# A change to a kernel

A Trainium2 kernel in raw Bass. Each change is traced through the code before it is run; then its result is given, and at the end why.

## The inputs

From the reference program:

~~~python
kernel_name = 'mk_adaln_d1_jaxref_r8_2c10f5'
~~~

The reference program's inputs, by name, type and shape:

~~~text
L0_attn_hidden_states: float32 [16, 256, 128]
L0_attn_Wq: float32 [256, 128]
L0_attn_Wk: float32 [256, 128]
L0_attn_Wv: float32 [128, 128]
L0_attn_Wo: float32 [128, 128]
L0_ffn_Ws: float32 [128, 8]
L0_ffn_bs: float32 [8]
L0_ffn_W1: float32 [8, 128, 512]
L0_ffn_b1: float32 [8, 512]
L0_ffn_W2: float32 [8, 512, 128]
L0_ffn_b2: float32 [8, 128]
L0_c: float32 [16, 128]
L0_wmod: float32 [128, 768]
~~~

## The kernel

This version passes the check below. Parts that the changes do not touch are left out, as marked.

~~~python
import concourse.bass as bass
from concourse import mybir
from contextlib import ExitStack
def adaln_block_kernel(
    nc: bass.Bass,
    x: bass.AP,
    wqk: bass.AP,
    wv: bass.AP,
    wo: bass.AP,
    ws: bass.AP,
    bs: bass.AP,
    w1: bass.AP,
# ... lines 13 to 18 left out
):
    fp32 = mybir.dt.float32
    bf16 = mybir.dt.bfloat16
    i32 = mybir.dt.int32
# ... lines 23 to 26 left out
    P = 128
    NTOK, D = x.shape
    NB = c.shape[0]
    SEQ = NTOK // NB
    NT = NTOK // P
# ... lines 32 to 38 stand in the diff
    BK = 64
    NE = ws.shape[1]
# ... lines 41 to 45 left out
    EPS_DEN = 2e-12
    ROW = 2 * D + NE
# ... lines 48 to 56 stand in the diff
    rows = nc.dram_tensor("token_rows", (NTOK, ROW), fp32).ap()
    modrow = nc.dram_tensor("mod_rows", (3, NB * D), fp32).ap()
    ctx = ExitStack()
    with ctx:
        def sb(name, shape, dt):
            return ctx.enter_context(nc.sbuf_tensor(name, shape, dt))
        def sem(name):
            return ctx.enter_context(nc.semaphore(name))
# ... lines 65 to 69 left out
        wqk_sb = sb("wqk_sb", [P, 4, P], fp32)
        wv_sb = sb("wv_sb", [P, 2, PAIRS * HD], fp32)
        wo_sb = sb("wo_sb", [P, D], fp32)
        ident = sb("ident", [P, P], fp32)
        ones_f = sb("ones_f", [P, P], fp32)
        mask = sb("mask", [P, 2, BK], fp32)
# ... lines 76 to 84 left out
        vare1 = sb("vare1", [P, NT], fp32)
# ... lines 86 to 98 stand in the diff
            at = taken[0]
            taken[0] += n * D
            v = area_f[0:NB, at:at + n * D]
# ... lines 102 to 117 left out
        x_t = [area_f[:, at + n * CAP:at + (n + 1) * CAP] for n in range(2)]
        at += 2 * CAP
        o_b = area_f[:, at:at + CT * D].rearrange("p (j d) -> p j d", j=CT)
        w1_sb = xall[:, :, :].rearrange("p t d -> p (t d)").rearrange("p (e f) -> p e f", e=NE)
# ... lines 122 to 128 stand in the diff
        rec = sb("rec", [P, 16, 2], fp32)
        y_tok = sb("y_tok", [P, 2, D], fp32)
        y_d = sb("y_d", [P, SEQ], fp32)
# ... lines 132 to 155 left out
        base = sb("base", [P, 2], i32)
# ... lines 157 to 166 left out
        after = sb("after", [P, P], bf16)
# ... lines 168 to 172 left out
        first = sb("first", [P, 4], fp32)
# ... lines 174 to 176 left out
        tok_i = sb("tok_i", [P, NE, CT], i32)
# ... lines 178 to 184 stand in the diff
        s_wf = sem("ffn_weights_loaded")
        s_c = sem("cond_loaded")
        s_k0 = sem("consts_zeroed")
        s_const = sem("consts_ready")
# ... lines 189 to 193 left out
        s_gbk = sem("gb_kept")
# ... lines 195 to 199 left out
        s_xn1 = sem("xn1_ready")
# ... lines 201 to 218 stand in the diff
        s_yt = sem("y_t_ready")
# ... lines 220 to 241 left out
        s_cb = sem("routing_consts_ready")
# ... lines 243 to 252 left out
        s_rep = [sem(f"probs_repeated_{n}") for n in ("first", "second")]
# ... lines 254 to 283 left out
        s_sc = sem("scattered")
        NX = 4
        def wait(eng, s, v):
            if isinstance(v, int) and v <= 0:
                return
# ... lines 289 to 297 stand in the diff
            eng.sem_inc(s_turn, 1)
        block = ctx.enter_context(nc.Block())
        @block.sync
        def _(eng):
# ... lines 302 to 308 left out
            eng.dma_start(wqk_sb[:, :, :], wqk.rearrange("p (g m) -> p g m", g=4)).then_inc(s_wa, 16)
# ... lines 310 to 312 left out
            eng.dma_start(bs_sb[:, :], bs.unsqueeze(0).broadcast_to([P, NE])).then_inc(s_wa, 16)
            eng.wait_ge(s_x, 16)
            for n in range(1, NX):
                t0 = UT + (n - 1) * (NT - UT) // (NX - 1)
                t1 = UT + n * (NT - UT) // (NX - 1)
                eng.dma_start(xall[:, t0:t1, :], xv[:, t0:t1, :]).then_inc(s_x, 16)
# ... lines 319 to 322 left out
            eng.wait_ge(s_modst, 48)
# ... lines 324 to 336 stand in the diff
                              x1[bb][:, :, :]).then_inc(s_x1o[bb], 16)
            def store_h2(v, bb):
# ... lines 339 to 363 stand in the diff
                store_h2(UNITS - 1, bb)
            eng.wait_ge(s_x1, 2 * UNITS + 1)
            eng.dma_start(w1_sb, w1.rearrange("e p f -> p e f")).then_inc(s_wf, 16)
            eng.wait_ge(s_h2, 2 * UNITS)
# ... lines 368 to 372 left out
        @block.gpsimd
# ... lines 374 to 379 stand in the diff
            nc.gpsimd.memset(half_neg[:, :], -0.5)
            for p in range(2):
# ... lines 382 to 396 stand in the diff
                          b2.rearrange("e d -> (e d)").unsqueeze(0).broadcast_to([P, NE * D])).then_inc(s_bias, 16)
            def routing_constants():
# ... lines 399 to 404 left out
                nc.gpsimd.memset(pick_t[:, :, P - 1:P], 1.0).then_inc(s_cb, 1)
                eng.wait_ge(s_cb, 1)
                nc.gpsimd.affine_select(out=own2[:, :, :, :], in_=own2[:, :, :, :], compare_op=ALU.is_ge, fill=0.0,
                                        base=0, pattern=[[-NE * NC, 2], [-NC, NE], [0, NC]], channel_multiplier=1)
                nc.gpsimd.affine_select(out=blk32[:, :], in_=blk32[:, :], compare_op=ALU.is_ge, fill=0.0, base=0,
                                        pattern=[[-32, 4], [0, 32]], channel_multiplier=1)
                nc.gpsimd.affine_select(out=upto[:, :], in_=upto[:, :], compare_op=ALU.is_ge, fill=0.0, base=0,
                                        pattern=[[1, P]], channel_multiplier=-1)
                nc.gpsimd.affine_select(out=after[:, :], in_=after[:, :], compare_op=ALU.is_gt, fill=0.0, base=0,
                                        pattern=[[-1, P]], channel_multiplier=1)
                nc.gpsimd.affine_select(out=sel[:, :], in_=sel[:, :], compare_op=ALU.not_equal, fill=1.0, base=0,
                                        pattern=[[-NC, NE]], channel_multiplier=1)
# ... lines 417 to 420 left out
                nc.gpsimd.affine_select(out=own2[:, :, :, :], in_=own2[:, :, :, :], compare_op=ALU.is_ge, fill=0.0,
                                        base=NC - 1, pattern=[[NE * NC, 2], [NC, NE], [0, NC]], channel_multiplier=-1)
                nc.gpsimd.affine_select(out=blk32[:, :], in_=blk32[:, :], compare_op=ALU.is_ge, fill=0.0, base=31,
                                        pattern=[[32, 4], [0, 32]], channel_multiplier=-1)
# ... lines 425 to 429 left out
                nc.gpsimd.tensor_tensor(fold[:, :], ident[:, 0:P // 2], ident[:, P // 2:P], ALU.add).then_inc(s_ci, 1)
                eng.wait_ge(s_ci, 3)
                nc.gpsimd.tensor_scalar(fold_s[:, :], fold[:, :], -0.5, None, ALU.mult)
                nc.gpsimd.affine_select(out=before32[:, :], in_=blk32[:, :], compare_op=ALU.is_gt, fill=0.0, base=0,
                                        pattern=[[1, P]], channel_multiplier=-1).then_inc(s_cb, 1)
            def rstd(n, s_mo, s_ve, s_rs, mom, vare, rs):
# ... lines 436 to 438 left out
                nc.gpsimd.tensor_scalar(vare, mom[:, :, 1], EPS_LN, None, ALU.add).then_inc(s_ve, 1)
                eng.wait_ge(s_ve, n + 1)
                nc.gpsimd.tensor_tensor(rs, vare, half_neg[:, 0:cols], ALU.pow).then_inc(s_rs, 1)
            def rstd1_of(n):
                t0, t1 = (0, UT) if n == 0 else (UT, NT)
# ... lines 444 to 453 stand in the diff
                t0 = v * UT + 2 * bb
                nc.gpsimd.tensor_tensor(x1[bb][:, :, :], gated[:, :, :], xall[:, bass.ds(t0, 2), :], ALU.add)\
                    .then_inc(s_x1, 1)
            def modulate2(v, bb):
                eng.wait_ge(s_h2o[bb], 16 * v + 16)
                n = 2 * v + bb
                eng.wait_ge(s_xn2, n + 1)
                b = v * 2 + bb
                nc.gpsimd.tensor_tensor(h2c[:, :, :], xn2[:, :, :],
                                        cb_sb[:, bass.ds(b, 1), :].broadcast_to([P, 2, D]), ALU.mult).then_inc(s_h2c, 1)
                eng.wait_ge(s_h2c, n + 2)
# ... lines 465 to 472 stand in the diff
            routing_constants()
            eng.wait_ge(s_bc, 48)
# ... lines 475 to 495 stand in the diff
                rstd2_of(UNITS - 1, bb)
                modulate2(UNITS - 1, bb)
            eng.wait_ge(s_gbk, 1)
            eng.dma_start(rows[:, D:2 * D].rearrange("(b n) d -> b n d", b=NB),
                          gb_mod[:, :].unsqueeze(1).broadcast_to([NB, SEQ, D])).then_inc(s_gbrow, 16)
# ... lines 501 to 508 left out
            def scatter(e):
                eng.wait_ge(s_o, e + 1)
                if e:
                    eng.wait_ge(s_sc, 16 * CT * e)
                for j in range(CT):
                    eng.indirect_dma_start(out=out[:, :],
                                           out_offset=bass.IndirectOffsetOnAxis(ap=idx[:, e, j:j + 1].bitcast(u32), axis=0),
                                           in_=o_sb[e % 2][:, j, :], in_offset=None, compute_op=ALU.add)\
                       .then_inc(s_sc, 16)
            for bb in range(2):
                eng.wait_ge(s_x1o[bb], 16 * UNITS + 16)
                eng.wait_ge(s_h2o[bb], 16 * UNITS + 16)
# ... lines 521 to 528 left out
            eng.wait_ge(s_sc, 16 * CT * NE)
        @block.scalar
# ... lines 531 to 544 stand in the diff
                    b = u * 2 + bb
                    k = nc.scalar.activation(h_t[:, bb * SEQ:(bb + 1) * SEQ], ps[:, B_FR, bb * SEQ:(bb + 1) * SEQ],
                                             ACT.Identity, scale=ca_t[:, bass.ds(b, 1)], bias=sa_t[:, bass.ds(b, 1)])
                k.then_inc(s_ht, 1)
# ... lines 549 to 565 stand in the diff
            def h2_copy(v, bb):
                eng.wait_ge(s_h2p, 2 * v + bb + 1)
# ... lines 568 to 599 stand in the diff
            for bb in range(2):
                h2_copy(UNITS - 1, bb)
            eng.wait_ge(s_cb, 2)
# ... lines 603 to 605 left out
            nc.scalar.activation(pr_rep[:, NT // 2:NT, :, :],
                                 pr[:, :, NT // 2:NT].rearrange("p e t -> p t e").unsqueeze(3)
                                 .broadcast_to([P, NT // 2, NE, NC]), ACT.Copy).then_inc(s_rep[1], 1)
            nc.scalar.activation(pr_te[:, :, :].rearrange("p t e -> p e t"), pr[:, :, :], ACT.Copy).then_inc(s_pte, 1)
            for n in range(2, 4):
                eng.wait_ge(s_ptp, n + 1)
                nc.scalar.activation(p_all[:, 512 * n:512 * n + 512], ps[:, n, :], ACT.Copy).then_inc(s_pall, 1)
# ... lines 613 to 629 left out
        def _(eng):
# ... lines 631 to 636 left out
            nc.vector.tensor_tensor(c_silu[:, :], c_sb[:, :], c_sig[:, :], ALU.mult).then_inc(s_mod[3], 1)
# ... lines 638 to 646 left out
            def normalise1(u):
                eng.wait_ge(s_rs1, 1 if isinstance(u, int) and u == 0 else 2)
                wait(eng, s_htp, u)
                for t in range(UT):
                    k = nc.vector.tensor_scalar(xn1[:, t, :],
                                                xall[:, bass.ds(u * UT + t, 1), :].rearrange("p o d -> p (o d)"),
# ... lines 653 to 680 stand in the diff
                nc.vector.tensor_copy(csum[:, 1:4], ps[:, B_PV, SEQ:SEQ + 3]).then_inc(s_cs, 1)
                eng.wait_ge(s_cs, Q + 1)
                nc.vector.tensor_tensor(y_t[:, bb, qd, :].rearrange("p (i q) -> p i q", i=4),
                                        ps[:, B_PV, 0:SEQ].rearrange("p (i q) -> p i q", i=4),
                                        csum[:, :].unsqueeze(2).broadcast_to([P, 4, BK]), ALU.add).then_inc(s_yt, 1)
            def y_norm(v, bb):
# ... lines 687 to 698 left out
            def gate(v, bb):
                eng.wait_ge(s_at, 2 * v + bb + 1)
                eng.wait_ge(s_x1, 2 * v + bb + 1)
                nc.vector.tensor_tensor(gated[:, :, :], ps[:, B_PO, SEQ:2 * SEQ].rearrange("p (t d) -> p t d", t=2),
                                        ga_sb[:, bass.ds(v * 2 + bb, 1), :].broadcast_to([P, 2, D]), ALU.mult)\
                    .then_inc(s_ga, 1)
            def moments2(v, bb):
                n = 2 * v + bb
                eng.wait_ge(s_x1, n + 2)
                for t in range(2):
                    k = nc.vector.bn_stats(stats2[:, t, :], x1[bb][:, t, :])
                k.then_inc(s_st2, 1)
                eng.wait_ge(s_st2, n + 1)
                alone(eng)
                for t in range(2):
                    k = nc.vector.bn_aggr(mom2[:, t, :], stats2[:, t, :])
                k.then_inc(s_mo2, 1)
            def normalise2(v, bb):
                n = 2 * v + bb
                eng.wait_ge(s_rs2, n + 1)
                eng.wait_ge(s_h2c, n + 1)
                for t in range(2):
                    k = nc.vector.tensor_scalar(xn2[:, t, :], x1[bb][:, t, :], mom2[:, t, 0:1], rstd2[:, t:t + 1],
                                                ALU.subtract, ALU.mult)
                k.then_inc(s_xn2, 1)
            def logits(v, bb):
                eng.wait_ge(s_lgp, 2 * v + bb + 1)
# ... lines 726 to 731 stand in the diff
            nc.vector.tensor_copy(mask[BK:P, :, :], mask[0:BK, :, :])
# ... lines 733 to 749 left out
            nc.vector.scalar_tensor_tensor(g_mag[:, :, :], g, -1.0, g, ALU.mult, ALU.max).then_inc(s_mod[8], 1)
# ... lines 751 to 753 left out
            nc.vector.scalar_tensor_tensor(modout[:, 0:4:3, :], g_sign[:, :, :], 1.0, g_mag[:, :, :],
# ... lines 755 to 793 stand in the diff
                k = nc.vector.tensor_scalar(digits[:, n:n + 1], part_i[:, :], NC - 1, shift, ALU.bitwise_and,
# ... lines 795 to 800 stand in the diff
            y_norm(v, 1)
            moments2(v, 0)
            gate(v, 1)
# ... lines 804 to 813 left out
            eng.wait_ge(s_lg, 2 * UNITS + 1)
# ... lines 815 to 898 left out
            for e in range(NE):
# ... lines 900 to 904 left out
                nc.vector.tensor_tensor(o_b[:, :, :], ps[:, 4 + e % 2, :].rearrange("p (j d) -> p j d", j=CT),
                                        b2_sb[:, e:e + 1, :].broadcast_to([P, CT, D]), ALU.add).then_inc(s_ob, 1)
                eng.wait_ge(s_ob, e + 1)
                if e >= 2:
                    eng.wait_ge(s_sc, 16 * CT * (e - 1))
# ... lines 910 to 916 left out
        def _(eng):
            mm = nc.tensor.matmul
# ... lines 919 to 966 stand in the diff
                               v_bd[par][:, 4 * bb + j, 4 * qd + cc, :], blocks[j][:, cc, :],
                               start=(j == 0), stop=(j == 3), skip_group_check=True)
                k.then_inc(s_pv, 1)
            def to_y_token(v, bb):
                eng.wait_ge(s_yt, 4 * v + 3 + bb)
                eng.wait_ge(s_lg, 2 * v + 1)
                if bb:
                    eng.wait_ge(s_ga, 2 * v + 1)
                for t in range(2):
                    for qd in range(2):
                        k = tr(ps[:, B_PO, (2 * t + qd) * P:(2 * t + qd + 1) * P], y_t[:, bb, qd, t * P:(t + 1) * P],
                               ident[:, :])
                k.then_inc(s_ya, 1)
            def to_y_d(v, bb):
                eng.wait_ge(s_yn, 2 * v + bb + 1)
                for t in range(2):
                    k = tr(ps[:, B_PO, t * P:(t + 1) * P], y_tok[:, t, :], ident[:, :])
                k.then_inc(s_ydp, 1)
            def project_out(v, bb):
                eng.wait_ge(s_yd, 2 * v + bb + 1)
                for t in range(2):
                    k = mm(ps[:, B_PO, SEQ + t * P:SEQ + (t + 1) * P], y_d[:, t * P:(t + 1) * P], wo_sb[:, :],
                           start=True, stop=True)
                k.then_inc(s_at, 1)
            def to_h2_t(v, bb, ga_count):
                eng.wait_ge(s_h2, 2 * v + bb + 1)
                eng.wait_ge(s_ga, ga_count)
                if bb:
                    eng.wait_ge(s_lg, 2 * v + 2)
                for t in range(2):
                    k = tr(ps[:, B_PO, t * P:(t + 1) * P], h2[bb][:, t, :], ident[:, :])
                k.then_inc(s_h2p, 1)
            def route(v, bb):
                eng.wait_ge(s_h2t, 2 * v + bb + 1)
                for t in range(2):
                    k = mm(ps[:, B_PO, SEQ + t * NE:SEQ + (t + 1) * NE], h2_t[:, t * P:(t + 1) * P], ws_sb[:, :],
                           start=True, stop=True)
                k.then_inc(s_lgp, 1)
            eng.wait_ge(s_const, 1)
            eng.wait_ge(s_mod[3], 1)
            tr(ps[:, 0, 0:NB], c_silu[:, :], ident[0:NB, 0:NB]).then_inc(s_mod[4], 1)
            eng.wait_ge(s_mod[5], 1)
            eng.wait_ge(s_mod[10], 16)
            mm(ps[:, 3, 0:NB], wmod_sb[:, D:2 * D], c_t[:, :], start=True, stop=True)
            mm(ps[:, 3, NB:2 * NB], wmod_sb[:, 0:D], c_t[:, :], start=True, stop=True)
            mm(ps[0:NB, 1, :], c_t[:, :], wmod_sb[:, 0:512], start=True, stop=True)
# ... lines 1013 to 1063 stand in the diff
                to_y_d(v, bb)
                project_out(v, bb)
# ... lines 1066 to 1076 left out
            eng.wait_ge(s_cb, 2)
            for n in range(len(SHIFTS)):
                last = n == len(SHIFTS) - 1
# ... lines 1080 to 1119 left out
            for e in range(NE):
# ... lines 1121 to 1134 left out
                for j in range(CT):
                    for k in range(FC):
                        last = mm(ps[:, 4 + e % 2, j * P:(j + 1) * P], g_sb[:, k, j * P:(j + 1) * P], w2_sb[:, e, k, :],
                                  start=(k == 0), stop=(k == FC - 1))
                last.then_inc(s_op, 1)
def kernel(L0_attn_hidden_states, L0_attn_Wq, L0_attn_Wk, L0_attn_Wv, L0_attn_Wo, L0_ffn_Ws, L0_ffn_bs, L0_ffn_W1,
# ... lines 1141 to 1144 left out
    from concourse.bass_utils import run_bass_kernel_spmd
# ... lines 1146 to 1152 stand in the diff
    b1 = a(L0_ffn_b1).reshape(ne, f // p, p).transpose(2, 0, 1).reshape(p, ne * (f // p))
    ins = {
        "x": a(L0_attn_hidden_states).reshape(nb * seq, d), "wqk": wqk, "wv": wv, "wo": a(L0_attn_Wo).T,
# ... lines 1156 to 1168 left out
~~~

## The check

Each version is built for the chip and then run in the instruction-level simulator with its race detector on. The run must end, and the outputs must be finite and agree with the reference within bounds. A version can fail by a data race, a semaphore race, a deadlock, NaN or inf, wrong values, a read of memory that it has not written, or a refusal by the build. The simulator fills memory that was never written with NaN and refuses most reads of bytes that still belong to an earlier tile.

## Change 1, to the kernel above

~~~diff
--- before.py
+++ after.py
@@ -32,7 +32,6 @@
     HD = 8
     PAIRS = D // HD // 2
     FD = 16
-    SECT = 6
     UT = 4
     UTOK = UT * P
     UNITS = NT // UT
@@ -48,9 +47,6 @@
     NC = 8
     NACT = 1024
     SHIFTS = [27, 24, 21, 18, 15, 12, 9, 6, 3, 0]
-    QPART = [0, 0, 0, 1, 1, 2]
-    KPART = [0, 1, 2, 0, 1, 0]
-    PARTS = [QPART, KPART, QPART, KPART]
     COL0, COL3, COL1 = 0, 256, 320
     WH = 260
     W2 = 132
@@ -86,13 +82,12 @@
         rstd1 = sb("rstd1", [P, NT], fp32)
         xn1 = sb("xn1", [P, UT, D], fp32)
         h_t = sb("h_t", [P, UTOK], fp32)
-        part = [[sb(f"part{b}{n}", [P, UTOK], bf16) for n in range(3)] for b in range(2)]
-        resid = [sb(f"resid{b}", [P, UTOK], fp32) for b in range(2)]
         area = sb("area", [P, 4, 16, UTOK], bf16)
-        qs = [area[0:SECT * FD, 2 * p, :, :] for p in range(2)]
-        ks = [area[0:SECT * FD, 2 * p + 1, :, :] for p in range(2)]
         area_f = area[:, :, :, :].rearrange("p a h t -> p (a h t)").bitcast(fp32)
         HALF = 2 * 16 * UTOK // 2
+        q_sb = [[area_f[:, (2 * p + g) * UTOK:(2 * p + g + 1) * UTOK] for g in range(2)] for p in range(2)]
+        k_bd = [[area_f[:, 4 * UTOK + (2 * p + g) * 2 * UTOK:4 * UTOK + (2 * p + g + 1) * 2 * UTOK]
+                 .rearrange("p (b a k) -> p b a k", b=UTOK // BK, a=2) for g in range(2)] for p in range(2)]
         wmod_sb = area_f[:, HALF:HALF + 6 * D]
         taken = [HALF + 6 * D]
         def small(n):
@@ -122,7 +117,10 @@
         w2_sb = modb[:, 0:2, :, :].rearrange("p a b d -> p (a b d)").rearrange("p (e k d) -> p e k d", e=NE, k=FC)
         v_bd = [sb(f"v_bd{p}", [P, UTOK // BK, PAIRS, 32], fp32) for p in range(2)]
         wgt = [sb(f"wgt{p}", [P, 4, 2, WH], fp32) for p in range(2)]
-        wgt2 = [sb(f"wgt2{p}", [P, 4, W2], fp32) for p in range(2)]
+        wgt2 = [sb(f"wgt2{p}", [P, 4, 2, W2], fp32) for p in range(2)]
+        head_i = sb("head_i", [P, 1], i32)
+        head_odd = sb("head_odd", [P, 1], i32)
+        head_m = sb("head_m", [P, 2], fp32)
         csum = sb("csum", [P, 4], fp32)
         y_t = sb("y_t", [P, 2, 2, SEQ], fp32)
         den = sb("den", [P, 16, 2], fp32)
@@ -178,7 +176,7 @@
         idx = sb("idx", [P, NE, CT], i32)
         o_sb = [sb(f"o_sb{n}", [P, CT, D], fp32) for n in range(2)]
         ps = ctx.enter_context(nc.psum_tensor("ps", [P, 8, 512], fp32))
-        B_S2, B_PV, B_FR, B_PO = 4, 5, 6, 7
+        B_F2, B_PV, B_FR, B_PO = 4, 5, 6, 7
         SLOT_BANK = [6, 0, 1, 2, 3, 7, 4, 5]
         s_x = sem("x_loaded")
         s_wa = sem("attention_weights_loaded")
@@ -201,18 +199,15 @@
         s_htp = sem("h_t_psum")
         s_ht = sem("h_t_ready")
         s_qkp = sem("qk_psum")
-        s_p1 = sem("part_high")
-        s_re = sem("residual_ready")
-        s_p2 = sem("part_middle")
-        s_p3 = sem("part_low")
-        s_stk = [sem(f"stack_dma{b}") for b in range(2)]
+        s_q = sem("q_ready")
+        s_k = sem("k_ready")
+        s_hi = sem("head_index")
+        s_hm = sem("head_masks")
         s_vp = sem("v_psum")
         s_va = sem("v_even_ready")
         s_vb = sem("v_odd_ready")
-        s_scA = sem("score_banks")
-        s_scB = sem("score_bank2")
-        s_sqA = sem("squared_banks")
-        s_sqB = sem("squared_bank2")
+        s_sc = sem("scores_psum")
+        s_sq = sem("squared")
         s_mk = sem("masked")
         s_pv = sem("pv_done")
         s_cs = sem("csum_ready")
@@ -289,9 +284,11 @@
             eng.wait_ge(s, v)
         def units(eng, unit):
             unit(0, 0, True, False)
-            with eng.Fori(0, (UNITS - 2) // 2) as it:
-                for par in (1, 0):
-                    unit(it * 2 + (2 - par), par, False, False)
+            unit(1, 1, False, False)
+            with eng.Fori(0, (UNITS - 4) // 2) as it:
+                for par in (0, 1):
+                    unit(it * 2 + (2 + par), par, False, False)
+            unit(UNITS - 2, 0, False, False)
             unit(UNITS - 1, 1, False, True)
         s_turn = sem("turn")
         def alone(eng):
@@ -324,13 +321,6 @@
             for n, t in enumerate((ga_sb, cb_sb, sb_sb)):
                 eng.dma_start(t[:, :, :].rearrange("p b d -> p (b d)"),
                               modrow[n, :].unsqueeze(0).broadcast_to([P, NB * D])).then_inc(s_bc, 16)
-            def stacks(n, par, gi):
-                eng.wait_ge(s_p3, n + 1)
-                dst = (qs, ks)[gi % 2][par]
-                g = gi // 2
-                for s in range(SECT):
-                    eng.dma_start(dst[FD * s:FD * s + FD, 8 * g:8 * g + 8, :], part[gi % 2][PARTS[gi][s]][:, :])\
-                       .then_inc(s_stk[gi % 2], 16)
             def store_x1(v, bb):
                 eng.wait_ge(s_x1, 2 * v + bb + 2)
                 eng.dma_start(out[bass.ds((v * 2 + bb) * SEQ, SEQ), :].rearrange("(t p) d -> p t d", p=P),
@@ -339,25 +329,11 @@
                 eng.wait_ge(s_h2, 2 * v + bb + 1)
                 eng.dma_start(rows[bass.ds((v * 2 + bb) * SEQ, SEQ), 0:D].rearrange("(t p) d -> p t d", p=P),
                               h2[bb][:, :, :]).then_inc(s_h2o[bb], 16)
-            for gi in range(4):
-                stacks(gi, 0, gi)
-            eng.wait_ge(s_gbk, 1)
-            eng.wait_ge(s_cb, 2)
             def unit(u, par, first, last):
                 if not first:
-                    store_x1(u - 1, 0)
-                if not last:
-                    stacks(4 * u + 4, 1 - par, 0)
-                if not first:
-                    store_h2(u - 1, 0)
-                    store_x1(u - 1, 1)
-                if not last:
-                    stacks(4 * u + 5, 1 - par, 1)
-                if not first:
-                    store_h2(u - 1, 1)
-                if not last:
-                    stacks(4 * u + 6, 1 - par, 2)
-                    stacks(4 * u + 7, 1 - par, 3)
+                    for bb in range(2):
+                        store_x1(u - 1, bb)
+                        store_h2(u - 1, bb)
             units(eng, unit)
             for bb in range(2):
                 store_x1(UNITS - 1, bb)
@@ -374,6 +350,7 @@
         def _(eng):
             eng.sem_inc(s_x1, 1)
             eng.sem_inc(s_h2c, 1)
+            nc.gpsimd.iota(head_i[:, :], pattern=[[0, 1]], base=0, channel_multiplier=1).then_inc(s_hi, 1)
             nc.gpsimd.memset(ident[:, :], 0.0).then_inc(s_k0, 1)
             nc.gpsimd.memset(ones_f[:, :], 1.0)
             nc.gpsimd.memset(mask[:, :, :], 1.0).then_inc(s_k0, 1)
@@ -382,15 +359,8 @@
                 nc.gpsimd.memset(wgt[p][:, :, 0, SEQ:SEQ + 3], 1.0)
                 nc.gpsimd.memset(wgt[p][:, :, 1, SEQ:SEQ + 1], 0.0)
                 nc.gpsimd.memset(wgt[p][:, :, 1, SEQ + 1:SEQ + 3], 1.0)
-                nc.gpsimd.memset(wgt2[p][:, :, 2 * BK:2 * BK + 2], 0.0)
-                nc.gpsimd.memset(wgt2[p][:, :, 2 * BK + 2:2 * BK + 3], 1.0)
-            eng.wait_ge(s_k0, 2)
-            nc.gpsimd.affine_select(out=ident[:, :], in_=ident[:, :], compare_op=ALU.not_equal, fill=1.0,
-                                    base=0, pattern=[[-1, P]], channel_multiplier=1)
-            nc.gpsimd.affine_select(out=mask[:, :, :], in_=mask[:, :, :], compare_op=ALU.is_ge, fill=0.0, base=0,
-                                    pattern=[[0, 2], [1, BK]], channel_multiplier=-1).then_inc(s_const, 1)
-            for p in range(2):
-                nc.gpsimd.memset(v_bd[p][:, :, :, :], 0.0)
+                nc.gpsimd.memset(wgt2[p][:, :, :, 2 * BK:2 * BK + 2], 0.0)
+                nc.gpsimd.memset(wgt2[p][:, :, :, 2 * BK + 2:2 * BK + 3], 1.0)
             nc.gpsimd.memset(csum[:, :], 0.0).then_inc(s_vz, 1)
             eng.dma_start(b1_sb[:, :, :], b1.rearrange("p (e k) -> p e k", e=NE)).then_inc(s_bias, 16)
             eng.dma_start(b2_sb[:, :, :].rearrange("p e d -> p (e d)"),
@@ -444,10 +414,6 @@
                 rstd(n, s_mo1, s_ve1, s_rs1, mom1[:, t0:t1, :], vare1[:, t0:t1], rstd1[:, t0:t1])
             def rstd2_of(v, bb):
                 rstd(2 * v + bb, s_mo2, s_ve2, s_rs2, mom2, vare2[:, :], rstd2[:, :])
-            def low_part(n, buf):
-                eng.wait_ge(s_p2, n + 1)
-                nc.gpsimd.tensor_tensor(part[buf][2][:, :], resid[buf][:, :], part[buf][1][:, :], ALU.subtract)\
-                    .then_inc(s_p3, 1)
             def residual_add(v, bb):
                 eng.wait_ge(s_x1o[bb], 16 * v + 16)
                 eng.wait_ge(s_ga, 2 * v + bb + 1)
@@ -465,8 +431,6 @@
                 nc.gpsimd.tensor_tensor(h2[bb][:, :, :], h2c[:, :, :],
                                         sb_sb[:, bass.ds(b, 1), :].broadcast_to([P, 2, D]), ALU.add).then_inc(s_h2, 1)
             rstd1_of(0)
-            for gi in range(4):
-                low_part(gi, gi % 2)
             rstd1_of(1)
             eng.wait_ge(s_mod[9], 1)
             nc.gpsimd.tensor_copy(gb_mod[:, :], modout[:, 3, :]).then_inc(s_gbk, 1)
@@ -475,21 +439,10 @@
             eng.wait_ge(s_x, 16 * NX)
             def unit(u, par, first, last):
                 if not first:
-                    low_part(4 * u + 3, 1)
-                    residual_add(u - 1, 0)
-                if not last:
-                    low_part(4 * u + 4, 0)
-                if not first:
-                    rstd2_of(u - 1, 0)
-                    modulate2(u - 1, 0)
-                    residual_add(u - 1, 1)
-                if not last:
-                    low_part(4 * u + 5, 1)
-                if not first:
-                    rstd2_of(u - 1, 1)
-                    modulate2(u - 1, 1)
-                if not last:
-                    low_part(4 * u + 6, 0)
+                    for bb in range(2):
+                        residual_add(u - 1, bb)
+                        rstd2_of(u - 1, bb)
+                        modulate2(u - 1, bb)
             units(eng, unit)
             for bb in range(2):
                 residual_add(UNITS - 1, bb)
@@ -531,14 +484,9 @@
         def _(eng):
             eng.wait_ge(s_c, 16)
             nc.scalar.activation(c_exp[:, :], c_sb[:, :], ACT.Exp, scale=-1.0).then_inc(s_mod[0], 1)
-            def high_part_of(u, gi):
-                n = 4 * u + gi
-                wait(eng, s_stk[gi % 2], (u * 2 + gi // 2) * 16 * SECT)
-                eng.wait_ge(s_qkp, n + 1)
-                nc.scalar.activation(part[gi % 2][0][:, :], ps[:, B_FR, :], ACT.Copy).then_inc(s_p1, 1)
-            def middle_part(n, buf):
-                eng.wait_ge(s_re, n + 1)
-                nc.scalar.activation(part[buf][1][:, :], resid[buf][:, :], ACT.Copy).then_inc(s_p2, 1)
+            def q_copy(u, g, par):
+                eng.wait_ge(s_qkp, 4 * u + 2 * g + 1)
+                nc.scalar.activation(q_sb[par][g], ps[:, B_FR if g else B_F2, :], ACT.Copy).then_inc(s_q, 1)
             def modulate1(u):
                 eng.wait_ge(s_htp, u + 1)
                 for bb in range(2):
@@ -549,17 +497,21 @@
             def v_even(u, par):
                 eng.wait_ge(s_vp, u + 1)
                 nc.scalar.activation(v_bd[par][0:BK, :, :, 0:HD].rearrange("p j r d -> p (j r) d"),
-                                     ps[0:BK, B_FR, :].rearrange("p (a d) -> p a d", d=HD), ACT.Copy).then_inc(s_va, 1)
-            def square(Q, sp, half):
-                eng.wait_ge(s_scA, 2 * Q + half + 1)
-                wait(eng, s_pv, Q - 1)
-                nc.scalar.activation(wgt[sp][:, 2 * half:2 * half + 2, :, 0:256],
-                                     ps[:, 2 * half:2 * half + 2, :].rearrange("p c (a q) -> p c a q", a=2),
-                                     ACT.Square, scale=0.25, bias=1.0).then_inc(s_sqA, 1)
-            def square2(Q, sp):
-                eng.wait_ge(s_scB, Q + 1)
-                nc.scalar.activation(wgt2[sp][:, :, 0:128], ps[:, B_S2, :].rearrange("p (c q) -> p c q", c=4),
-                                     ACT.Square, scale=0.25, bias=1.0).then_inc(s_sqB, 1)
+                                     ps[0:BK, B_F2, :].rearrange("p (a d) -> p a d", d=HD), ACT.Copy).then_inc(s_va, 1)
+            def square(u, qd, bb, half):
+                eng.wait_ge(s_sc, 6 * u + 3 * qd + bb + 2)
+                wait(eng, s_pv, 4 * u + 2 * qd + bb - 1)
+                k = nc.scalar.activation(wgt[bb][:, 2 * half:2 * half + 2, :, 0:256],
+                                         ps[:, 2 * half:2 * half + 2, :].rearrange("p c (a q) -> p c a q", a=2),
+                                         ACT.Square, scale=0.25, bias=1.0)
+                if half:
+                    k.then_inc(s_sq, 1)
+            def square2(u, qd):
+                eng.wait_ge(s_sc, 6 * u + 3 * qd + 1)
+                wait(eng, s_pv, 4 * u + 2 * qd - 2)
+                nc.scalar.activation(wgt2[qd][:, :, :, 0:2 * BK],
+                                     ps[:, 0:4, 0:4 * BK].rearrange("p c (b q) -> p c b q", b=2),
+                                     ACT.Square, scale=0.25, bias=1.0).then_inc(s_sq, 1)
             def y_copy(v, bb):
                 eng.wait_ge(s_ydp, 2 * v + bb + 1)
                 nc.scalar.activation(y_d[:, :], ps[:, B_PO, 0:SEQ], ACT.Copy).then_inc(s_yd, 1)
@@ -568,32 +520,35 @@
                 nc.scalar.activation(h2_t[:, :], ps[:, B_PO, 0:SEQ], ACT.Copy).then_inc(s_h2t, 1)
             eng.wait_ge(s_mod[11], 1)
             modulate1(0)
-            for gi in range(2):
-                high_part_of(0, gi)
-                middle_part(gi, gi % 2)
+            q_copy(0, 0, 0)
             eng.wait_ge(s_vinit, 1)
             v_even(0, 0)
-            for gi in range(2, 4):
-                high_part_of(0, gi)
-                middle_part(gi, gi % 2)
             def unit(u, par, first, last):
-                for s in range(4):
-                    Q = u * 4 + s
-                    square(Q, s % 2, 0)
-                    if (s == 0 and not first) or (s > 0 and not last):
-                        middle_part(4 * u + s + 3, (s + 1) % 2)
-                    if s >= 2 and not first:
-                        h2_copy(u - 1, s - 2)
-                    if s == 2 and not last:
-                        v_even(u + 1, 1 - par)
-                    square(Q, s % 2, 1)
-                    square2(Q, s % 2)
-                    if s < 2 and not first:
-                        y_copy(u - 1, s)
-                    if s == 0 and not last:
-                        modulate1(u + 1)
-                    if not last:
-                        high_part_of(u + 1, s)
+                square2(u, 0)
+                square(u, 0, 0, 0)
+                if not first:
+                    y_copy(u - 1, 0)
+                square(u, 0, 0, 1)
+                q_copy(u, 1, par)
+                square(u, 0, 1, 0)
+                square(u, 0, 1, 1)
+                if not first:
+                    y_copy(u - 1, 1)
+                square2(u, 1)
+                if not last:
+                    modulate1(u + 1)
+                square(u, 1, 0, 0)
+                square(u, 1, 0, 1)
+                if not last:
+                    q_copy(u + 1, 0, 1 - par)
+                if not first:
+                    h2_copy(u - 1, 0)
+                square(u, 1, 1, 0)
+                square(u, 1, 1, 1)
+                if not last:
+                    v_even(u + 1, 1 - par)
+                if not first:
+                    h2_copy(u - 1, 1)
             units(eng, unit)
             for bb in range(2):
                 y_copy(UNITS - 1, bb)
@@ -653,28 +608,30 @@
                                                 mom1[:, bass.ds(u * UT + t, 1), 0:1].rearrange("p o d -> p (o d)"),
                                                 rstd1[:, bass.ds(u * UT + t, 1)], ALU.subtract, ALU.mult)
                 k.then_inc(s_xn1, 1)
-            def residual(n, buf):
-                eng.wait_ge(s_p1, n + 1)
-                wait(eng, s_p3, n - 1)
-                nc.vector.tensor_tensor(resid[buf][:, :], ps[:, B_FR, :], part[buf][0][:, :], ALU.subtract)\
-                    .then_inc(s_re, 1)
+            def k_copy(u, g, par):
+                eng.wait_ge(s_qkp, 4 * u + 2 * g + 2)
+                eng.wait_ge(s_hm, 3)
+                src = ps[:, B_F2 if g else B_FR, :].rearrange("p (b k) -> p b k", k=BK)
+                for h in range(2):
+                    k = nc.vector.tensor_scalar(k_bd[par][g][:, :, h, :], src, head_m[:, h:h + 1], None, ALU.mult)
+                k.then_inc(s_k, 1)
             def v_odd(u, par):
                 eng.wait_ge(s_vp, u + 1)
                 nc.vector.tensor_copy(v_bd[par][BK:P, :, :, HD + 1:2 * HD + 1].rearrange("p j r d -> p (j r) d"),
-                                      ps[BK:P, B_FR, :].rearrange("p (a d) -> p a d", d=HD)).then_inc(s_vb, 1)
-            def mask_half(Q, sp, half):
-                eng.wait_ge(s_sqA, 2 * Q + half + 1)
-                w = wgt[sp][:, 2 * half:2 * half + 2, :, :]
-                m2 = mask[:, :, :].rearrange("p a q -> p (a q)").unsqueeze(1).broadcast_to([P, 2, 2 * BK])
-                m1 = mask[:, 0:1, :].broadcast_to([P, 2, BK])
+                                      ps[BK:P, B_F2, :].rearrange("p (a d) -> p a d", d=HD)).then_inc(s_vb, 1)
+            def mask_first(u, qd, bb):
+                eng.wait_ge(s_sq, 6 * u + 3 * qd + bb + 2)
+                w = wgt[bb]
+                m2 = mask[:, :, :].rearrange("p a q -> p (a q)").unsqueeze(1).broadcast_to([P, 4, 2 * BK])
+                m1 = mask[:, 0:1, :].broadcast_to([P, 4, BK])
                 d = w[:, :, 1, 0:2 * BK]
                 nc.vector.scalar_tensor_tensor(d, d, 1.0, m2, ALU.add, ALU.mult)
                 d = w[:, :, 0, 0:BK]
                 nc.vector.scalar_tensor_tensor(d, d, 1.0, m1, ALU.add, ALU.mult).then_inc(s_mk, 1)
-            def mask_2(Q, sp):
-                eng.wait_ge(s_sqB, Q + 1)
-                d = wgt2[sp][:, :, 0:BK]
-                nc.vector.scalar_tensor_tensor(d, d, 1.0, mask[:, 0:1, :].broadcast_to([P, 4, BK]), ALU.add, ALU.mult)\
+            def mask_2(u, qd):
+                eng.wait_ge(s_sq, 6 * u + 3 * qd + 1)
+                d = wgt2[qd][:, :, :, 0:BK].rearrange("p c b q -> p (c b) q")
+                nc.vector.scalar_tensor_tensor(d, d, 1.0, mask[:, 0:1, :].broadcast_to([P, 8, BK]), ALU.add, ALU.mult)\
                     .then_inc(s_mk, 1)
             def y_out(Q, bb, qd):
                 eng.wait_ge(s_pv, Q + 1)
@@ -726,6 +683,12 @@
                 nc.vector.tensor_tensor(lg[:, :, bass.ds(v * UT + 2 * bb, 2)],
                                         ps[:, B_PO, SEQ:SEQ + 2 * NE].rearrange("p (t e) -> p e t", t=2),
                                         bs_sb[:, :].unsqueeze(2).broadcast_to([P, NE, 2]), ALU.add).then_inc(s_lg, 1)
+            eng.wait_ge(s_hi, 1)
+            nc.vector.tensor_scalar(head_odd[:, :], head_i[:, :], FD, None, ALU.bitwise_and).then_inc(s_hm, 1)
+            eng.wait_ge(s_hm, 1)
+            nc.vector.tensor_scalar(head_m[:, 1:2], head_odd[:, :], 1.0 / FD, None, ALU.mult).then_inc(s_hm, 1)
+            eng.wait_ge(s_hm, 2)
+            nc.vector.tensor_scalar(head_m[:, 0:1], head_m[:, 1:2], -1.0, 1.0, ALU.mult, ALU.add).then_inc(s_hm, 1)
             eng.wait_ge(s_x, 16)
             moments1(0, 0, UT)
             eng.wait_ge(s_const, 1)
@@ -755,39 +718,50 @@
                                            ALU.subtract, ALU.mult)
             nc.vector.tensor_scalar(modout[:, 1, :], mod_sb[:, 4, :], 1.0, None, ALU.add)
             nc.vector.tensor_copy(modout[:, 2, :], mod_sb[:, 3, :]).then_inc(s_mod[9], 1)
-            for gi in range(2):
-                residual(gi, gi % 2)
+            k_copy(0, 0, 0)
             eng.wait_ge(s_vinit, 1)
             v_odd(0, 0)
             eng.wait_ge(s_x, 16 * NX)
             moments1(1, UT, NT)
-            for gi in range(2, 4):
-                residual(gi, gi % 2)
             eng.wait_ge(s_bc, 48)
             def unit(u, par, first, last):
-                for s in range(4):
-                    Q = u * 4 + s
-                    if s == 0 and not last:
-                        normalise1(u + 1)
-                    mask_half(Q, s % 2, 0)
-                    if s < 2 and not first:
-                        y_norm(u - 1, s)
-                    if s in (1, 2) and not first:
-                        moments2(u - 1, s - 1)
-                    if s == 2 and not last:
-                        v_odd(u + 1, 1 - par)
-                    mask_half(Q, s % 2, 1)
-                    mask_2(Q, s % 2)
-                    if s >= 2 and not first:
-                        logits(u - 1, s - 2)
-                    if s in (1, 2) and not first:
-                        normalise2(u - 1, s - 1)
-                    if not (first and s == 0):
-                        y_out(Q - 1, (s - 1) % 2, ((s - 1) % 4) // 2)
-                    if s < 2 and not first:
-                        gate(u - 1, s)
-                    if not last:
-                        residual(4 * u + 4 + s, s % 2)
+                v = u - 1
+                if not first:
+                    if not (isinstance(u, int) and u == 1):
+                        logits(v - 1, 1)
+                if not last:
+                    normalise1(u + 1)
+                mask_2(u, 0)
+                if not first:
+                    y_out(4 * v + 3, 1, 1)
+                    y_norm(v, 0)
+                mask_first(u, 0, 0)
+                if not first:
+                    gate(v, 0)
+                k_copy(u, 1, par)
+                if not first:
+                    y_norm(v, 1)
+                    moments2(v, 0)
+                mask_first(u, 0, 1)
+                y_out(4 * u, 0, 0)
+                if not first:
+                    normalise2(v, 0)
+                mask_2(u, 1)
+                y_out(4 * u + 1, 1, 0)
+                if not first:
+                    gate(v, 1)
+                mask_first(u, 1, 0)
+                if not last:
+                    k_copy(u + 1, 0, 1 - par)
+                if not first:
+                    moments2(v, 1)
+                    logits(v, 0)
+                mask_first(u, 1, 1)
+                y_out(4 * u + 2, 0, 1)
+                if not last:
+                    v_odd(u + 1, 1 - par)
+                if not first:
+                    normalise2(v, 1)
             units(eng, unit)
             eng.wait_ge(s_cb, 2)
             for n, shift in enumerate(SHIFTS):
@@ -795,6 +769,7 @@
                                         ALU.logical_shift_left)
             k.then_inc(s_bs, 1)
             v = UNITS - 1
+            logits(v - 1, 1)
             y_norm(v, 0)
             y_out(4 * UNITS - 1, 1, 1)
             gate(v, 0)
@@ -919,48 +894,54 @@
             tr = nc.tensor.transpose
             def to_h_t(u):
                 eng.wait_ge(s_xn1, u + 1)
-                wait(eng, s_re, 4 * u)
+                wait(eng, s_q, 2 * u)
                 for t in range(UT):
                     k = tr(ps[:, B_FR, t * P:(t + 1) * P], xn1[:, t, :], ident[:, :])
                 k.then_inc(s_htp, 1)
-            def project(u, gi):
+            def project_q(u, g):
                 eng.wait_ge(s_ht, u + 1)
-                wait(eng, s_re, 4 * u + gi)
-                if gi == 2:
+                wait(eng, s_k, 2 * u + g)
+                mm(ps[:, B_FR if g else B_F2, :], wqk_sb[:, 2 * g, :], h_t[:, :], start=True, stop=True)\
+                    .then_inc(s_qkp, 1)
+            def project_k(u, g):
+                eng.wait_ge(s_ht, u + 1)
+                if g:
                     eng.wait_ge(s_va, u + 1)
                     eng.wait_ge(s_vb, u + 1)
-                mm(ps[:, B_FR, :], wqk_sb[:, gi, :], h_t[:, :], start=True, stop=True).then_inc(s_qkp, 1)
+                mm(ps[:, B_F2 if g else B_FR, :], wqk_sb[:, 2 * g + 1, :], h_t[:, :], start=True, stop=True)\
+                    .then_inc(s_qkp, 1)
             def project_v(u):
-                eng.wait_ge(s_re, 4 * u + 2)
+                eng.wait_ge(s_q, 2 * u + 1)
                 for j in range(UTOK // BK):
                     for hh in range(2):
-                        k = mm(ps[BK * hh:BK * hh + BK, B_FR, j * BK:(j + 1) * BK], h_t[:, j * BK:(j + 1) * BK],
+                        k = mm(ps[BK * hh:BK * hh + BK, B_F2, j * BK:(j + 1) * BK], h_t[:, j * BK:(j + 1) * BK],
                                wv_sb[:, hh, :], start=True, stop=True)
                 k.then_inc(s_vp, 1)
-            def scores(Q, par, bb, pair, key, bank, col):
+            def score(par, qd, bb, key, cc, col):
                 t0 = bb * SEQ
-                for hh in range(2):
-                    head = 2 * pair + hh
-                    k = mm(ps[BK * hh:BK * hh + BK, bank, col:col + SEQ - key * BK],
-                           ks[par][:, head, t0 + key * BK:t0 + (key + 1) * BK],
-                           qs[par][:, head, t0 + key * BK:t0 + SEQ], start=True, stop=True)
-                return k
-            def scores_half(Q, par, bb, qd, half):
-                wait(eng, s_sqA, 2 * Q + half - 1)
-                for cc in range(2 * half, 2 * half + 2):
-                    for key, col in ((0, COL0), (3, COL3), (1, COL1)):
-                        k = scores(Q, par, bb, 4 * qd + cc, key, cc, col)
-                k.then_inc(s_scA, 1)
-            def scores_2(Q, par, bb, qd):
-                wait(eng, s_sqB, Q)
-                for cc in range(4):
-                    k = scores(Q, par, bb, 4 * qd + cc, 2, B_S2, cc * 2 * BK)
-                k.then_inc(s_scB, 1)
-            def weighted(Q, par, sp, bb, qd):
-                wait(eng, s_yt, Q)
-                eng.wait_ge(s_mk, 3 * Q + 3)
-                blocks = [wgt[sp][:, :, 0, 0:SEQ + 3], wgt[sp][:, :, 1, BK:SEQ + 3],
-                          wgt2[sp][:, :, 0:2 * BK + 3], wgt[sp][:, :, 1, 0:BK]]
+                r = slice(2 * FD * cc, 2 * FD * cc + 2 * FD)
+                return mm(ps[:, cc, col:col + SEQ - key * BK],
+                          k_bd[par][qd][r, 4 * bb + key, :, :].rearrange("p a k -> p (a k)"),
+                          q_sb[par][qd][r, t0 + key * BK:t0 + SEQ], start=True, stop=True)
+            def scores(u, par, qd, bb):
+                wait(eng, s_sq, 6 * u + 3 * qd + bb + 1)
+                for key, col in ((0, COL0), (1, COL1), (3, COL3)):
+                    for cc in range(4):
+                        k = score(par, qd, bb, key, cc, col)
+                k.then_inc(s_sc, 1)
+            def scores_2(u, par, qd):
+                eng.wait_ge(s_q, 2 * u + qd + 1)
+                eng.wait_ge(s_k, 2 * u + qd + 1)
+                wait(eng, s_sq, 6 * u + 3 * qd)
+                for bb in range(2):
+                    for cc in range(4):
+                        k = score(par, qd, bb, 2, cc, 2 * BK * bb)
+                k.then_inc(s_sc, 1)
+            def weighted(u, par, qd, bb):
+                wait(eng, s_yt, 4 * u + 2 * qd + bb)
+                eng.wait_ge(s_mk, 6 * u + 3 * qd + bb + 2)
+                blocks = [wgt[bb][:, :, 0, 0:SEQ + 3], wgt[bb][:, :, 1, BK:SEQ + 3],
+                          wgt2[qd][:, :, bb, 0:2 * BK + 3], wgt[bb][:, :, 1, 0:BK]]
                 for j in range(4):
                     for cc in range(4):
                         k = mm(ps[32 * cc:32 * cc + 32, B_PV, j * BK:SEQ + (3 if j < 3 else 0)],
@@ -1013,51 +994,57 @@
             mm(ps[0:NB, 2, 0:256], c_t[:, :], wmod_sb[:, 512:768], start=True, stop=True).then_inc(s_mod[6], 1)
             eng.wait_ge(s_wa, 80)
             to_h_t(0)
-            for gi in range(2):
-                project(0, gi)
+            project_q(0, 0)
+            project_k(0, 0)
             project_v(0)
-            for gi in range(2, 4):
-                project(0, gi)
             eng.wait_ge(s_mod[7], 1)
             def unit(u, par, first, last):
-                for s in range(4):
-                    Q = u * 4 + s
-                    bb, qd = s % 2, s // 2
-                    if qd == 0:
-                        for b in range(2):
-                            eng.wait_ge(s_stk[b], (u * 2 + 1) * 16 * SECT)
-                    else:
-                        for b in range(2):
-                            eng.wait_ge(s_stk[b], (u * 2 + 2) * 16 * SECT)
-                    scores_half(Q, par, bb, qd, 0)
-                    if s < 2 and not first:
-                        to_y_token(u - 1, s)
-                    if s >= 2 and not first:
-                        to_h2_t(u - 1, s - 2, 2 * u)
-                    if s == 2 and not last:
-                        project_v(u + 1)
-                    scores_half(Q, par, bb, qd, 1)
-                    scores_2(Q, par, bb, qd)
-                    if s == 0 and not first:
-                        weighted(Q - 1, 1 - par, 1, 1, 1)
-                    if s < 2 and not first:
-                        to_y_d(u - 1, s)
-                    if s >= 2 and not first:
-                        route(u - 1, s - 2)
-                    if s == 0 and not last:
-                        to_h_t(u + 1)
-                    if s > 0 and not last:
-                        project(u + 1, s)
-                    if s > 0:
-                        weighted(Q - 1, par, (s - 1) % 2, (s - 1) % 2, (s - 1) // 2)
-                    if s < 2 and not first:
-                        project_out(u - 1, s)
-                    if s == 0 and not last:
-                        project(u + 1, 0)
+                v = u - 1
+                scores_2(u, par, 0)
+                if not first:
+                    if not (isinstance(u, int) and u == 1):
+                        route(v - 1, 1)
+                    weighted(v, 1 - par, 1, 1)
+                    to_y_token(v, 0)
+                scores(u, par, 0, 0)
+                project_q(u, 1)
+                if not first:
+                    to_y_d(v, 0)
+                project_k(u, 1)
+                if not first:
+                    project_out(v, 0)
+                scores(u, par, 0, 1)
+                if not first:
+                    to_y_token(v, 1)
+                weighted(u, par, 0, 0)
+                if not last:
+                    to_h_t(u + 1)
+                if not first:
+                    to_y_d(v, 1)
+                scores_2(u, par, 1)
+                weighted(u, par, 0, 1)
+                if not first:
+                    project_out(v, 1)
+                scores(u, par, 1, 0)
+                if not last:
+                    project_q(u + 1, 0)
+                if not first:
+                    to_h2_t(v, 0, 2 * u)
+                if not last:
+                    project_k(u + 1, 0)
+                scores(u, par, 1, 1)
+                if not first:
+                    route(v, 0)
+                weighted(u, par, 1, 0)
+                if not last:
+                    project_v(u + 1)
+                if not first:
+                    to_h2_t(v, 1, 2 * u)
             units(eng, unit)
             v = UNITS - 1
+            route(v - 1, 1)
             to_y_token(v, 0)
-            weighted(4 * UNITS - 1, 1, 1, 1, 1)
+            weighted(v, 1, 1, 1)
             for bb in range(2):
                 if bb:
                     to_y_token(v, bb)
@@ -1146,7 +1133,7 @@
     a = np.asarray
     nb, seq, d = L0_attn_hidden_states.shape
     heads, fd, hd, p = 16, 16, 8, 128
-    feat = lambda w: a(w).reshape(2, heads // 2, fd, d).transpose(3, 0, 2, 1).reshape(d, 2, 1, p)
+    feat = lambda w: a(w).reshape(2, 1, p, d).transpose(3, 0, 1, 2)
     wqk = np.concatenate([feat(L0_attn_Wq), feat(L0_attn_Wk)], axis=2).reshape(d, 4 * p)
     wv = a(L0_attn_Wv).reshape(heads // 2, 2, hd, d).transpose(3, 1, 0, 2).reshape(d, d)
     ne, _, f = L0_ffn_W1.shape
~~~

### Trace

1. Hunks in order.
 - Constants: `SECT`, `QPART`, `KPART` and `PARTS` go.
 - Buffers: `part`, `resid`, `qs`, `ks` go. `q_sb` and `k_bd` become views of `area_f`. `wgt2` gains a size-2 dim. `head_i`, `head_odd`, `head_m` are new.
 - PSUM: `B_S2` is renamed `B_F2`, bank 4.
 - Semaphores: the part, stack and score names go. `s_q`, `s_k`, `s_hi`, `s_hm`, `s_sc`, `s_sq` arrive.
 - `units`: two units are peeled at each end.
 - Sync queue: the stack DMAs go, and so do its waits on `s_gbk` and `s_cb`.
 - GpSimd: an iota is added. The `wgt2` memsets are widened. The `s_k0` wait, both selects on `ident` and `mask`, and the `v_bd` memsets go. `low_part` goes.
 - ScalarE, VectorE and TensorE: new q/k copies, score order and unit bodies.
 - Host: `feat` has a new layout.

2. Area views. `HALF = 2 * 16 * UTOK // 2` is 16*512 = 8192 fp32. `q_sb` takes 4*512 = 2048 fp32. `k_bd` starts at 2048 and takes four pieces of 1024, ending at 6144. `wmod_sb` starts at 8192. Do the views overlap the modulation weights? 6144 < 8192, so no. Each `k_bd` piece is 8 blocks × 2 × 64 = 1024, which matches its rearrange.

3. Head masks. `head_i` is written by the iota with `.then_inc(s_hi, 1)`, and VectorE waits `s_hi` 1. `head_odd` is p AND 16, as int32. `head_m[:, 1:2]` is that times 1/16, so 0 or 1. `head_m[:, 0:1]` is 1 minus it. Each step waits for `s_hm` 1 and then 2, and `k_copy` waits for 3. The reads are ordered.

4. Score operands. `r = slice(2 * FD * cc, ...)` starts at 0, 32, 64 and 96, each with K = 32. Are the starts legal row tiles? The Trainium skill's TensorE page gives 0/32/64/96. The four tiles write banks `cc` = 0 to 3, one bank per row tile, so the rule against different row tiles in one bank is met. Columns: key 0 takes 0–255, key 3 takes 320−64 = 256–319, key 1 takes 320–511. These fill 512 exactly.

5. Score semaphore counts. Per unit `scores_2` and `scores` increment in the order 2, (0,0), (0,1), 2, (1,0), (1,1), six in all. `square2(u, 0)` waits 6u+1 and `square(u,0,0,·)` waits 6u+2. For `qd` = 1 the waits are 6u+4, 6u+5 and 6u+6. As numbers these agree with the issue order.

6. Is `s_sc` one semaphore with one meaning? The diff adds `s_sc = sem("scores_psum")`. Further down the same scope the unchanged line reads `s_sc = sem("scattered")`. The second assignment rebinds the name before any engine block is traced, so `scores` and `scatter` both use the object "scattered". GpSimd's `eng.wait_ge(s_sc, 16 * CT * e)` can then be met in part by the 6*UNITS score increments, and so can VectorE's `eng.wait_ge(s_sc, 16 * CT * (e - 1))`. Neither wait shows any longer that the scatters have landed. This is a real semaphore fault, but it lies in the expert phase at the tail.

7. Constants. The removed block held
 `nc.gpsimd.affine_select(out=mask[:, :, :], ...).then_inc(s_const, 1)`
 and, before it, the select that put 1.0 on the diagonal of `ident`. After the change GpSimd runs `memset(ident, 0.0)`, `memset(ones_f, 1.0)`, `memset(mask, 1.0)`, the `wgt` and `wgt2` memsets, the `csum` memset with `s_vz`, and then the bias DMAs. Is the block re-added elsewhere? No added line names `s_const`, `ident` or `affine_select`. The hunk header 15 → 8 agrees with nine lines removed and two replaced, and the next hunk's offset is −30 as it should be, so nothing was moved unseen.

8. Who waits on `s_const`? TensorE's first waits are `eng.wait_ge(s_const, 1)` and then `eng.wait_ge(s_mod[3], 1)`, ahead of the first transpose. VectorE has, after `moments1(0, 0, UT)`, another `eng.wait_ge(s_const, 1)`. No printed line now increments `s_const`, so both stay at value 0. Some GpSimd and other lines are left out and could in principle hold another increment. The printed producer was the select that finished the constants, and the waits ask for 1, which is what that one increment gave.

9. Following the stop. VectorE is parked before `tensor_copy(mask[BK:P, ...])`, so it never reaches the modulation chain, including `s_mod[9]`. TensorE never issues `tr(ps[:, 0, 0:NB], ...)` with `s_mod[4]`. GpSimd passes `rstd1_of(0)` at best and cannot pass `eng.wait_ge(s_mod[9], 1)`, which comes from VectorE. ScalarE waits at `s_mod[11]` or earlier in the modulation. Sync cannot pass `s_modst` 48, which follows the modulation output. All five queues are held with no DMA left that raises `s_const`.

10. Can another failure come first? Before the stop the queues run loads, memsets, the iota, the head masks and the first statistics. The head masks are ordered by step 3. The `csum` and `wgt` memsets have no reader yet. The shared `s_sc` of step 6 is touched first by `scores`, behind TensorE's `s_const` wait, so it is never raised. The zero `ident` and the unzeroed `v_bd` would spoil values later, and `routing_constants` would read a zero `ident` into `fold`. All of that is behind the same stop.

11. Remaining places. `units` runs units 0 and 1, then pairs from 2, then UNITS−2 and UNITS−1. `par` is u mod 2 throughout. The `u == 1` guard skips `route(v - 1, 1)` and `logits(v - 1, 1)`, for which v−1 = −1, and the tails run `route(v - 1, 1)` and `logits(v - 1, 1)` for the last pending unit. The removed sync waits on `s_gbk` and `s_cb` only gated the loop there. Bank 4 in turn holds q0, v and k1: `project_v` waits `s_q` 2u+1, `project_k` with g = 1 waits `s_va` and `s_vb`, and `project_q(u+1, 0)` waits `s_k` 2u+2. These close.

12. Ranking. The lost `s_const` increment is met first, on every schedule, at the head of TensorE's queue. The rebound `s_sc` would be a semaphore fault, and the lost `ident` diagonal, triangular `mask` and `v_bd` zeroes would give bad values or reads, but execution does not get there. The forecast is a hang.

Verdict before the run: it deadlocks (chance of passing: 2 in 100).

### Result

The version deadlocked.

~~~text
DeadlockException: Deadlock detected!
simulate(): machine quiescent with 17 timeline(s) still parked — deadlock:
  core 0 I-1314: parked on SemWait { wait: SyncWait { sync_type: semaphore, id: 105, ant_name: Some("consts_ready"), wait_mode: sem_ge_imm, wait_value: Some(1), wait_reg: None }, receive_overhead_ns: 7 }
  core 0 I-234: parked on SemWait { wait: SyncWait { sync_type: semaphore, id: 125, ant_name: Some("ln1_moments"), wait_mode: sem_ge_imm, wait_value: Some(2), wait_reg: None }, receive_overhead_ns: 8 }
  core 0 I-2528: parked on SemWait { wait: SyncWait { sync_type: semaphore, id: 105, ant_name: Some("consts_ready"), wait_mode: sem_ge_imm, wait_value: Some(1), wait_reg: None }, receive_overhead_ns: 12 }
[cut]
~~~

## Trying a fix

Steps 7 to 9 found it: I-1314 and I-2528 are parked on consts_ready for 1, and I-234 on ln1_moments for 2, which belongs behind VectorE's wait. The list is cut. Step 6's second binding of s_sc is mended too.

~~~diff
--- before.py
+++ after.py
@@ -207,5 +207,5 @@
         s_va = sem("v_even_ready")
         s_vb = sem("v_odd_ready")
-        s_sc = sem("scores_psum")
+        s_score_ps = sem("scores_psum")
         s_sq = sem("squared")
         s_mk = sem("masked")
@@ -362,4 +362,11 @@
                 nc.gpsimd.memset(wgt2[p][:, :, :, 2 * BK:2 * BK + 2], 0.0)
                 nc.gpsimd.memset(wgt2[p][:, :, :, 2 * BK + 2:2 * BK + 3], 1.0)
+            eng.wait_ge(s_k0, 2)
+            nc.gpsimd.affine_select(out=ident[:, :], in_=ident[:, :], compare_op=ALU.not_equal, fill=1.0,
+                                    base=0, pattern=[[-1, P]], channel_multiplier=1)
+            nc.gpsimd.affine_select(out=mask[:, :, :], in_=mask[:, :, :], compare_op=ALU.is_ge, fill=0.0, base=0,
+                                    pattern=[[0, 2], [1, BK]], channel_multiplier=-1).then_inc(s_const, 1)
+            for p in range(2):
+                nc.gpsimd.memset(v_bd[p][:, :, :, :], 0.0)
             nc.gpsimd.memset(csum[:, :], 0.0).then_inc(s_vz, 1)
             eng.dma_start(b1_sb[:, :, :], b1.rearrange("p (e k) -> p e k", e=NE)).then_inc(s_bias, 16)
@@ -500,5 +507,5 @@
                                      ps[0:BK, B_F2, :].rearrange("p (a d) -> p a d", d=HD), ACT.Copy).then_inc(s_va, 1)
             def square(u, qd, bb, half):
-                eng.wait_ge(s_sc, 6 * u + 3 * qd + bb + 2)
+                eng.wait_ge(s_score_ps, 6 * u + 3 * qd + bb + 2)
                 wait(eng, s_pv, 4 * u + 2 * qd + bb - 1)
                 k = nc.scalar.activation(wgt[bb][:, 2 * half:2 * half + 2, :, 0:256],
@@ -508,5 +515,5 @@
                     k.then_inc(s_sq, 1)
             def square2(u, qd):
-                eng.wait_ge(s_sc, 6 * u + 3 * qd + 1)
+                eng.wait_ge(s_score_ps, 6 * u + 3 * qd + 1)
                 wait(eng, s_pv, 4 * u + 2 * qd - 2)
                 nc.scalar.activation(wgt2[qd][:, :, :, 0:2 * BK],
@@ -929,5 +936,5 @@
                     for cc in range(4):
                         k = score(par, qd, bb, key, cc, col)
-                k.then_inc(s_sc, 1)
+                k.then_inc(s_score_ps, 1)
             def scores_2(u, par, qd):
                 eng.wait_ge(s_q, 2 * u + qd + 1)
@@ -937,5 +944,5 @@
                     for cc in range(4):
                         k = score(par, qd, bb, 2, cc, 2 * BK * bb)
-                k.then_inc(s_sc, 1)
+                k.then_inc(s_score_ps, 1)
             def weighted(u, par, qd, bb):
                 wait(eng, s_yt, 4 * u + 2 * qd + bb)
~~~

The restored block supplies the one s_const increment, the diagonal of ident, the triangular mask and zeroed v_bd before s_vz. Scores count six per unit on their own semaphore, so scatter waits count only scatters. The new name adds no semaphore allocation, since both already existed. The remaining risk is a fault in the new unit schedule or a name clash in left-out lines, neither yet exercised; the printed counts close. Chance of passing: 83 in 100.

The patched version passed the check.

The pass bears out the missing block as the cause of the stop, as far as the simulator checks; the patched version was not run on a chip. The patch cures the lost increment and restores the constants with it, and gives up no part of the change. It went in together with the rename, and no run tested either alone, so the rename is not proven necessary. The "one s_const increment" is the one printed. Tying "ln1_moments" to VectorE's stop rests on a left-out semaphore line, though `moments1(1, UT, NT)` does stand behind the wait.

## Why change 1 failed

A wait whose increment is gone is never met; the rule is in the code and the message. Before the change, the select on `mask` carried the increment as the last of the two selects, so one count stood for both finished constants. Incrementing alone would have left them wrong.

The second fault's rule: a name bound twice before the engine blocks are traced gives every user the later semaphore. Before the change `s_sc` had only one printed binding.

A chip would hang too (not run); the Trainium skill's page on debugging hangs lists unsatisfiable semaphore waits as a usual cause.

The trace in hindsight. The forecast was right, by the real cause: steps 7 to 9 decided it. Step 9 is too broad in one place: it puts VectorE's stop before "the modulation chain", but the `c_silu` product that raises `s_mod[3]` stands ahead of that stop, so only the later links are lost. Its bound on GpSimd, past `rstd1_of(0)` at best, fits the message. Step 8 allowed for left-out lines holding another increment; the message settles that none arrived. Step 6's second fault stands in the code: the patched version removes it by the rename to `s_score_ps`, though no run reached it.

To carry over. When a hunk removes lines that carry a `.then_inc`, list every semaphore they increment and check that the remaining producers still reach the count of each wait; and check each new semaphore's name against the other assignments in the same scope.
